# A change to a kernel

A Trainium2 kernel in raw Bass. Each change is traced through the code before it is run; then its result is given, and at the end why.

## The inputs

From the reference program:

~~~python
kernel_name = 'mk_gps_d2_gnn_r16_a26f34'
~~~

The reference program's inputs, by name, type and shape:

~~~text
x: float32 [3125, 256]
src: int32 [100000]
dst: int32 [100000]
edge_weight: float32 [100000]
L0_gnn_W_self: float32 [256, 256]
L0_gnn_W_neighbor: float32 [256, 256]
L0_gnn_bias: float32 [256]
L0_mix_W_qkv: float32 [256, 768]
L0_mix_b_qkv: float32 [768]
L0_mix_W_out: float32 [256, 256]
L0_mix_b_out: float32 [256]
L0_ffn_W1: float32 [256, 1024]
L0_ffn_b1: float32 [1024]
L0_ffn_Wg: float32 [1024, 8]
L0_ffn_bg: float32 [8]
L0_ffn_Wd: float32 [8, 1024, 256]
L0_ffn_bd: float32 [8, 256]
L1_gnn_weight: float32 [256, 256]
L1_gnn_bias: float32 [256]
L1_mix_Wq: float32 [256, 256]
L1_mix_bq: float32 [256]
L1_mix_Wk: float32 [256, 256]
L1_mix_bk: float32 [256]
L1_mix_Wv: float32 [256, 256]
L1_mix_bv: float32 [256]
L1_mix_Wo: float32 [256, 256]
L1_mix_bo: float32 [256]
L1_mix_W1: float32 [256, 1024]
L1_mix_b1: float32 [1024]
L1_mix_W2: float32 [1024, 256]
L1_mix_b2: float32 [256]
L1_mix_ln1_g: float32 [256]
L1_mix_ln1_b: float32 [256]
L1_mix_ln2_g: float32 [256]
L1_mix_ln2_b: float32 [256]
L1_ffn_Wg: float32 [256, 8]
L1_ffn_bg: float32 [8]
L1_ffn_W1: float32 [8, 256, 512]
L1_ffn_b1: float32 [8, 512]
L1_ffn_W2: float32 [8, 512, 256]
L1_ffn_b2: float32 [8, 256]
~~~

## The kernel

This version passes the check below. Parts that the changes do not touch are left out, as marked.

~~~python
import math
from contextlib import ExitStack
import concourse.bass as bass
from concourse import mybir
F32 = mybir.dt.float32
BF16 = mybir.dt.bfloat16
I32 = mybir.dt.int32
ALU = mybir.AluOpType
ACT = mybir.ActivationFunctionType
AX = mybir.AxisListType
# ... lines 11 to 23 stand in the diff
FF = 1024
# ... lines 25 to 27 left out
G = 5
NS = NB // G
# ... lines 30 to 33 left out
ALLP = 2 * N // PT + E0
DT = 20
AA, AB = 2, 4
FOUR, TWO, AG = (0, 2, 3, 4), (2, 3), 3
AC = 2 * len(FOUR)
AP = len(TWO) + AG
AR = NB - AC - AP * (NS - 2)
ds = bass.ds
def take(eng, sem, n=1):
    eng.wait_ge(sem, n)
    eng.sem_clear(sem)
class Chain:
    def __init__(self, eng, sem):
        self.eng, self.sem, self.n = eng, sem, 0
    def __call__(self, ins):
        ins.then_inc(self.sem, 1)
        self.n += 1
        self.eng.wait_ge(self.sem, self.n)
    def restart(self):
        if self.n:
            self.eng.sem_clear(self.sem)
        self.n = 0
def program(nc, a, out):
    ctx = ExitStack()
    with ctx:
        def sb(name, shape, dt=F32):
            return ctx.enter_context(nc.sbuf_tensor(name, shape, dt))
        def sem(name):
            return ctx.enter_context(nc.semaphore(name))
        def pair(name):
            return [sem(name + "0"), sem(name + "1")]
# ... lines 65 to 72 stand in the diff
        agg_rows1 = nc.dram_tensor("agg_rows1", (N, D + 1), F32).ap()
        rows_x = nc.dram_tensor("rows_x", (N, D), F32).ap()
        sorted_in = nc.dram_tensor("sorted_in", (E0 * CAP, D), F32).ap()
        sorted_out = nc.dram_tensor("sorted_out", (ALLP * PT, D), F32).ap()
        tile_min = nc.dram_tensor("tile_min", (TR, TC), F32).ap()
        tile_max = nc.dram_tensor("tile_max", (TR, TC), F32).ap()
# ... lines 79 to 86 stand in the diff
        next_col = sb("next_col", [B, 1])
        zeros = sb("zeros", [B, D])
        region = sb("region", [B, E0])
# ... lines 90 to 108 stand in the diff
        pos_out = sb("pos_out", [B, 2, NB])
        pos_tab = sb("pos_tab", [B, 2, NB], I32)
# ... lines 111 to 147 left out
        def cut(at, n, parts=B):
            return arena[0:parts, at:at + n]
        row_a = cut(0, 2560).rearrange("p (i n) -> p i n", i=G)
# ... lines 151 to 156 left out
        ek = cut(12740, 2560).rearrange("p (i n) -> p i n", i=G)
        v1 = cut(15300, G * 258).rearrange("p (i c n) -> p i c n", i=G, c=2)
# ... lines 159 to 165 stand in the diff
        agg_s = sb("agg_s", [B, G, D + 1])
        kvf = cut(17740, 512, 128)
# ... lines 168 to 174 left out
        blk, blk_i = sb("blk", [NB, 3]), sb("blk_i", [NB, 2], I32)
        st4 = sb("st4", [128, KC, 2])[:, :, :]
# ... lines 177 to 188 stand in the diff
        l_x, l_edge, l_w0, l_wh, l_l1, l_c, l_bc, l_b1 = (
            sem(n) for n in ("x_loaded", "edges_loaded", "w_mix0_loaded", "w_hid0_loaded", "w_layer1_loaded",
                             "w_c_loaded", "biases_c_loaded", "b1_loaded"))
        const_full, edge_f_full, edge_ps_full, edge_ps_free = (
            sem(n) for n in ("consts_made", "edges_as_float", "edge_turn_full", "edge_turn_free"))
# ... lines 194 to 208 stand in the diff
        y_dve, y_free = pair("y_ps_full"), pair("y_ps_free")
        ps_full = sem("ps_stage_full")
        t_full = sem("turned_full")
        v_full = sem("vector_stage_full")
        ht_full = pair("hidden_full")
        act_in2, act_out2 = pair("phi_act_in"), pair("phi_act_out")
        act_in, act_out = sem("act_in"), sem("act_out")
        sums_full = sem("sums_over_nodes_full")
        k4_full, k4_used = sem("key4_full"), sem("keys_used")
        aggt_free, aggs_ready, aggs_in = sem("agg_rows_stored"), sem("step_aggs_stored"), sem("step_aggs_loaded")
        w_full, w_free = pair("expert_w_full"), pair("expert_w_free")
        xa_in, xa_used = sem("x_rows_loaded"), sem("x_rows_used")
        rowa_full, rowa_free, rowa_in, rowa_used = (
            sem(n) for n in ("row_a_full", "row_a_stored", "row_a_loaded", "row_a_used"))
        rowb_full, rowb_free, rowb_in, rowb_used = (
            sem(n) for n in ("row_b_full", "row_b_stored", "row_b_loaded", "row_b_used"))
        q_full, q_free, phi_full = sem("queries1_full"), sem("queries1_stored"), sem("phi_full")
# ... lines 226 to 252 left out
        block = ctx.enter_context(nc.Block())
        @block.sync
        def _(sp):
# ... lines 256 to 258 left out
            def sorted_rows(layer):
                sp.wait_ge(routes_full, layer + 1)
                for e in range(E0):
                    tail = sp.value_load(tail_tab[0:1, e:e + 1], min_val=CAP * e, max_val=CAP * e + N)
                    sp.dma_start(sorted_in[ds(tail, PT), :].rearrange("(i p) d -> p i d", p=B),
                                 zeros[:, :].unsqueeze(1).to_broadcast([B, PT // B, D])).then_inc(tails_stored, 16)
                sp.wait_ge(tails_stored, 16 * E0 * (layer + 1))
                sp.wait_ge((rowx_free, fout_free)[layer], 16)
                sp.wait_ge(scattered, 16 * (NB * (1, 3)[layer] + 1))
                for e in range(E0):
                    n = sp.value_load(pair_tab[0:1, e:e + 1], min_val=1, max_val=MAXP)
                    with sp.Fori(0, n) as t:
                        take(sp, xin_free)
# ... lines 272 to 280 stand in the diff
            sp.dma_start(wqkvs[:, :, 0:3 * D], wview(a["L0_mix_W_qkv"])).then_inc(l_w0, 16)
# ... lines 282 to 290 left out
            sp.wait_ge(minmax_stored, 32)
# ... lines 292 to 298 stand in the diff
            take(sp, blk_full)
            sp.dma_start(block_lo, blk_i[:, 0:1]).then_inc(blk_stored, 16)
# ... lines 301 to 307 stand in the diff
            sp.dma_start(bg_bc[:, :], row(a["L0_ffn_bg"])).then_inc(l_wh, 16)
            for i, n in enumerate("qkv"):
# ... lines 310 to 313 left out
            with sp.Fori(0, NS) as s:
                take(sp, xa_used)
                sp.dma_start(x1, rows(a["x"], s)).then_inc(xa_in, 16)
                sp.dma_start(y, rows(feat0, s)).then_inc(xa_in, 16)
                take(sp, rowa_full)
                sp.dma_start(rows(rows_a, s), row_a).then_inc(rowa_free, 16)
# ... lines 320 to 323 left out
            for g in range(ALLP // 3):
                sp.dma_start(ov[g], zeros[:, :].unsqueeze(1).to_broadcast([B, 6, D])).then_inc(out_filled, 16)
# ... lines 326 to 398 left out
            for j in range(2):
# ... lines 400 to 406 stand in the diff
            pool.memset(ones[:, :], 1.0)
            pool.memset(zeros[:, :], 0.0)
# ... lines 409 to 411 left out
            chain(pool.affine_select(out=ident[:, :], in_=ident[:, :], compare_op=ALU.not_equal, fill=1.0,
                                     base=0, pattern=[[-1, 128]], channel_multiplier=1))
# ... lines 414 to 425 stand in the diff
            take(pool, xg_clear)
            chain(pool.memset(xg[:, :, D:D + 1], 1.0))
# ... lines 428 to 448 stand in the diff
                full = w_full[e % 2]
                if layer == 0:
# ... lines 451 to 456 left out
            def scatter(n, src):
                take(pool, pos_full)
                for k in range(n):
                    for i in range(G):
                        pool.indirect_dma_start(
                            sorted_in, bass.IndirectOffsetOnAxis(ap=pos_cur[:, k, i:i + 1], axis=0),
                            src[:, i, :], None).then_inc(scattered, 16)
            def collect(s, j, dsts):
# ... lines 465 to 468 left out
                for k, dst in enumerate(dsts):
                    for i in range(G):
# ... lines 471 to 491 stand in the diff
                expert_w(0, e)
# ... lines 493 to 498 left out
            with pool.Fori(1, NS) as s:
# ... lines 500 to 517 stand in the diff
            take(pool, sorted_done)
# ... lines 519 to 523 left out
        def _(pe):
            def mm(o, w, r, first, last, check=True):
                return pe.matmul(o, w, r, start=first, stop=last, skip_group_check=not check)
            def zero(ps, cols, start, stop):
                return mm(ps[:, 0:cols], zero_w[:, :], zero_r[:, 0:cols], start, stop, False)
# ... lines 529 to 540 left out
                    pe.sem_clear(t_full)
# ... lines 542 to 548 stand in the diff
                if g >= 2:
# ... lines 550 to 557 stand in the diff
            take(pe, w_prep)
# ... lines 559 to 567 left out
            for c in range(KC):
# ... lines 569 to 588 stand in the diff
                    take(pe, deg_full[j])
                    for t in range(DT):
# ... lines 591 to 617 left out
            def experts(layer, w1, w2, n):
# ... lines 619 to 627 left out
                for e in range(E0):
                    trips = pe.value_load(pair_tab[0:1, e:e + 1], min_val=1, max_val=MAXP)
                    pe.wait_ge(w_full[e % 2], loads(layer, e))
                    with pe.Fori(0, trips):
# ... lines 632 to 640 left out
                        for i in range(2):
                            take(pe, y_free[i])
                            for j in range(n):
                                last = mm(ps_y[i][0:B, 0:D], ht[:, j, B * i:B * i + B], w2(e)[:, j, :],
# ... lines 645 to 653 stand in the diff
                for i in range(G):
# ... lines 655 to 659 left out
                    take(pe, y_free[i % 2])
# ... lines 661 to 667 stand in the diff
                for c in range(KC):
# ... lines 669 to 672 left out
                for i in range(G):
                    for c in range(KC):
# ... lines 675 to 681 stand in the diff
            for r in range(KC):
# ... lines 683 to 694 left out
            zero(ps_kv, NB, True, False)
# ... lines 696 to 702 stand in the diff
                take(pe, v_full)
                turn_rows(agg_s, row_a[:, :, D:2 * D])
# ... lines 705 to 746 left out
            zero(ps_kv, NB, False, True).then_inc(deg_ps_full, 1)
            experts(0, lambda e: w_h, lambda e: wd_sb[e % 2], J0)
            zero(ps_kv, 258, True, False)
# ... lines 750 to 761 stand in the diff
# ... lines 762 to 784 left out
                for i in range(G):
                    take(pe, y_free[i % 2])
                    for j in range(JF):
                        last = mm(ps_y[i % 2][0:B, 0:D], ht[:, j, B * i:B * i + B], w2m[:, j, :], j == 0, j == JF - 1)
                    last.then_inc(y_dve[i % 2], 1)
# ... lines 790 to 796 stand in the diff
                    turned(i)
                    take(pe, y_free[i % 2])
                    for c in range(KC):
# ... lines 800 to 813 stand in the diff
# ... lines 814 to 820 left out
        def _(act):
            chain = Chain(act, act_s)
            def copy_turned(n):
                for i in range(G):
# ... lines 825 to 827 left out
                    act.sem_inc(t_free[i % 2], 1)
# ... lines 829 to 847 left out
            def keep_aggregate(b, ap):
                cols = ap.shape[1]
# ... lines 850 to 859 left out
            def experts(layer, n, b):
# ... lines 861 to 871 left out
                for e in range(E0):
                    trips = act.value_load(pair_tab[0:1, e:e + 1], min_val=1, max_val=MAXP)
                    first = act.value_load(before_tab[0:1, e:e + 1], min_val=e, max_val=ALLP - E0 + e)
                    with act.Fori(0, trips) as t:
# ... lines 876 to 885 left out
                        pair = nc.s_assert_within(act.snap(first + t), 0, ALLP - 1,
                                                  skip_runtime_bounds_check_because="ALLP pairs hold all rows")
# ... lines 888 to 989 left out
        def _(dve):
            chain = Chain(dve, dve_s)
            ts, tt, stt = dve.tensor_scalar, dve.tensor_tensor, dve.scalar_tensor_tensor
# ... lines 993 to 1015 left out
            def norm_rows(dst, src, g=None, beta=None):
# ... lines 1017 to 1022 left out
                if g is not None:
# ... lines 1024 to 1032 stand in the diff
            dv = e_f32[0].rearrange("q (c e) -> q c e", c=TC)
            dve.tensor_reduce(st_min[:, :], dv, AX.X, ALU.min)
            chain(dve.tensor_reduce(st_max[:, :], dv, AX.X, ALU.max))
# ... lines 1036 to 1042 stand in the diff
                if g < 4:
# ... lines 1044 to 1074 left out
            chain(dve.tensor_reduce(blk[:, 0:1], t_val, AX.X, ALU.min))
# ... lines 1076 to 1095 stand in the diff
            chain(dve.tensor_reduce(st4, wq4, AX.X, ALU.add))
# ... lines 1097 to 1114 left out
            dve.sem_inc(setup_done, 1)
# ... lines 1116 to 1145 stand in the diff
            with dve.Fori(0, NS) as s:
# ... lines 1147 to 1149 left out
                for i in range(G):
                    take(dve, h_dve[i % 2])
                    tt(row_b[:, i, 0:512], ps_h[i % 2][0:B, :], bias0[:, 0:512], ALU.add).then_inc(h_free[i % 2], 1)
# ... lines 1153 to 1157 left out
                    if i < G - 1:
                        last.then_inc(y_free[i % 2], 1)
                chain(last)
# ... lines 1161 to 1166 stand in the diff
                chain(tt(st[:, 8, :], st[:, 6, :], st[:, 3, :], ALU.mult))
# ... lines 1168 to 1181 left out
                dve.sem_inc(t_free[0], 1)
# ... lines 1183 to 1188 stand in the diff
            chain(ts(st2[:, 0:2], st2[:, 0:2], 1e-12, None, ALU.max))
# ... lines 1190 to 1197 left out
            dve.sem_inc(y_free[0], 1)
# ... lines 1199 to 1201 left out
            dve.sem_inc(y_free[1], 1)
            take(dve, rowa_free, 16)
            dve.sem_inc(rowa_used, 1)
# ... lines 1205 to 1211 stand in the diff
# ... lines 1212 to 1214 left out
            def degrees(t0):
# ... lines 1216 to 1223 stand in the diff
                pr = ps_t[0][0:B, 0:E0 * G].rearrange("p (i e) -> p i e", i=G)
                chain(tt(lg[:, :, :], pr, cnt[:, :].unsqueeze(1).to_broadcast([B, G, E0]), ALU.add))
                chain(tt(cnt[:, :], cnt[:, :], ps_t[0][0:B, E0 * G:E0 * G + E0], ALU.add))
                dve.sem_inc(t_free[0], 1)
# ... lines 1228 to 1258 left out
            def experts(layer):
                for e in range(E0):
# ... lines 1261 to 1263 left out
                    with dve.Fori(0, trips):
                        take(dve, yout_free, 16)
                        for i in range(2):
                            take(dve, y_dve[i])
                            last = tt(y_out[:, i, :], ps_y[i][0:B, 0:D], be[:, e % 2, :], ALU.add)
                            if i == 0:
                                last.then_inc(y_free[0], 1)
                        chain(last)
                        dve.sem_inc(y_free[1], 1)
# ... lines 1273 to 1280 left out
            def layer0(s, more):
# ... lines 1282 to 1290 stand in the diff
                take(dve, rowx_free, 16)
# ... lines 1292 to 1297 left out
                landed = s * (16 * G) + 16
                dve.wait_ge(scattered, landed if isinstance(s, int) else dve.snap(landed))
# ... lines 1300 to 1327 left out
            def result0(s):
                landed = (s + 1) * (16 * G)
                if not isinstance(s, int):
                    landed = dve.snap(landed)
# ... lines 1332 to 1422 left out
            def mixer(b, stages):
# ... lines 1424 to 1431 stand in the diff
                    take(dve, h_dve[i % 2])
# ... lines 1433 to 1439 left out
                    if i < G - 1:
                        last.then_inc(h_free[i % 2], 1)
                chain(last)
                dve.sem_inc(h_free[0], 1)
# ... lines 1444 to 1458 left out
                dve.sem_inc(rowb_used, 1)
# ... lines 1460 to 1465 stand in the diff
                chain(dve.reciprocal(rs[:, :], sd[:, :]))
# ... lines 1467 to 1471 left out
                landed = s * (32 * G) + 16 * (NB + 1)
                dve.wait_ge(scattered, landed if isinstance(s, int) else dve.snap(landed))
                chain(ts(row_a[:, :, D:2 * D], row_a[:, :, 0:D], 0.0, None, ALU.min))
# ... lines 1475 to 1480 stand in the diff
                chain(stt(out=f_out, in0=row_a[:, :, 0:D], scalar=-1.0, in1=f_out, op0=ALU.add, op1=ALU.add))
                dve.sem_inc(fout_full, 1)
                norm(row_a[:, :, D:2 * D], f_out)
                dve.sem_inc(v_full, 1)
# ... lines 1485 to 1490 stand in the diff
                dve.sem_inc(t_free[0], 1)
# ... lines 1492 to 1513 left out
            def sum_step(p, j, first, last):
# ... lines 1515 to 1518 left out
                landed = (p + 1) * (32 * G) + (16 * NB if j == 0 else 0)
# ... lines 1520 to 1551 left out
~~~

## The check

Each version is built for the chip and then run in the instruction-level simulator with its race detector on. The run must end, and the outputs must be finite and agree with the reference within bounds. A version can fail by a data race, a semaphore race, a deadlock, NaN or inf, wrong values, a read of memory that it has not written, or a refusal by the build. The simulator fills memory that was never written with NaN and refuses most reads of bytes that still belong to an earlier tile.

## Change 1, to the kernel above

~~~diff
--- before.py
+++ after.py
@@ -11,13 +11,16 @@
 N, E, D = 3125, 100000, 256
 B = 125
 NB = N // B
-NT = E // B
 KC = D // 128
-GS, GR = 7, 5
+ET = 128
+TR, TC = 98, 8
+NT = TR * TC
+TRF = 96
+GS, GR = 8, 4
 CH = GS * GR
-NTP = NT + CH
-MAXCH = -(-NT // CH)
-TR, TC = 100, NT // 100
+NTP = NT + CH + 4
+MAXT = NT - CH + 1
+NO_DST, NO_SRC = 8192, N
 H0, E0 = 1024, 8
 H1, E1 = 512, 8
 J0, J1 = H0 // 128, H1 // 128
@@ -65,8 +68,8 @@
         banks = [ctx.enter_context(nc.psum_tensor(f"bank{i}", [128, 512], F32)) for i in range(8)]
         ps_agg, ps_kv = banks[0], banks[7]
         ps_t, ps_h, ps_y = banks[1:3], banks[3:5], banks[5:7]
-        feat0 = nc.dram_tensor("feat0", (N, D), F32).ap()
-        feat1 = nc.dram_tensor("feat1", (N, D), F32).ap()
+        feat0 = nc.dram_tensor("feat0", (N + 1, D), F32).ap()
+        feat1 = nc.dram_tensor("feat1", (N + 1, D), F32).ap()
         rows_a = nc.dram_tensor("rows_a", (N, 2 * D), F32).ap()
         rows_b = nc.dram_tensor("rows_b", (N, 3 * D), F32).ap()
         agg_rows0 = nc.dram_tensor("agg_rows0", (N, D), F32).ap()
@@ -79,8 +82,8 @@
         block_lo = nc.dram_tensor("block_lo", (NB, 1), I32).ap()
         block_n = nc.dram_tensor("block_n", (NB, 1), I32).ap()
         ident = sb("ident", [128, 128])
-        iota = sb("iota", [B, B])
-        base = sb("base", [B, NB])
+        iota = sb("iota", [ET, B])
+        base = sb("base", [ET, NB])
         base_col = sb("base_col", [NB, 1])
         ones = sb("ones", [128, B])
         upper = sb("upper", [B, B])
@@ -90,19 +93,19 @@
         pair_at = sb("pair_at", [B, MAXP])
         zero_w = sb("zero_w", [1, 128], BF16)
         zero_r = sb("zero_r", [1, 512], BF16)
-        dst_f = sb("dst_f", [B, NTP])
-        w_f = sb("w_f", [B, NTP])
-        src_i = sb("src_i", [B, NTP], I32)
+        dst_f = sb("dst_f", [ET, NTP])
+        w_f = sb("w_f", [ET, NTP])
+        src_i = sb("src_i", [ET, NTP], I32)
         lo_tab = sb("lo_tab", [1, NB], I32)
-        n_tab = sb("n_tab", [1, NB], I32)
-        cum_tab = sb("cum_tab", [1, NB + 1], I32)
-        cum_f = sb("cum_f", [1, NB + 1])
-        n_f = sb("n_f", [1, NB])
-        idx_cur = sb("idx_cur", [B, CH], I32)
-        dst_cur = sb("dst_cur", [B, CH])
-        w_cur = sb("w_cur", [B, CH])
-        xg = sb("xg", [B, CH, D + 1])
-        oh = sb("oh", [B, CH, B])
+        tail_n = sb("tail_n", [1, NB], I32)
+        idx_cur = [sb(f"idx_cur{j}", [ET, CH], I32) for j in range(2)]
+        idx_tail = sb("idx_tail", [ET, 1], I32)
+        dst_cur = sb("dst_cur", [ET, CH])
+        w_cur = sb("w_cur", [ET, CH])
+        dst_tail = sb("dst_tail", [ET, 1])
+        w_tail = sb("w_tail", [ET, 1])
+        xg = sb("xg", [ET, CH + 1, D + 1])
+        oh = sb("oh", [ET, CH + 1, B])
         inv_out = sb("inv_out", [B, NB])
         pos_f = sb("pos_f", [B, 2, NB])
         pos_up = sb("pos_up", [B, 2, NB])
@@ -159,7 +162,7 @@
         t4f = cut(12740, 512, 128)
         bv_rows = cut(13252, 250, 128).rearrange("p (c n) -> p c n", c=2)
         sums = [(x1, y, row_a[:, :, 0:D], f_out),
-                tuple(xg[:, G * k:G * k + G, 0:D] for k in range(4))]
+                tuple(xg[0:B, G * k:G * k + G, 0:D] for k in range(4))]
         x_big = cut(0, 6400).rearrange("p (b d) -> p b d", b=NB)
         agg_t = sb("agg_t", [B, D + 1])
         b_tmp = agg_t[:, 0:D]
@@ -177,12 +180,14 @@
         st2 = sb("st2", [128, 2])
         def scratch(rows, at, n):
             return xg[0:rows, at:at + n, :].rearrange("p a b -> p (a b)")
-        e_i32 = [scratch(TR, 4 * i, 4)[:, 0:TC * B].bitcast(I32) for i in range(2)]
-        e_f32 = [scratch(TR, 8 + 4 * i, 4)[:, 0:TC * B] for i in range(3)]
-        src_hi, src_lo = cut(8960, NT), cut(2560, NT)
-        oh_lo = [cut(2560 + NT + i * (DT * B // 2), DT * B // 2).bitcast(BF16)
+        e_i32 = [scratch(TR, 4 * i, 4)[:, 0:TC * ET].bitcast(I32) for i in range(2)]
+        e_f32 = [scratch(TR, 8 + 4 * i, 4)[:, 0:TC * ET] for i in range(3)]
+        e_rows = (e_i32[0], e_i32[1], e_f32[2])
+        ND = 40 * DT
+        src_hi, src_lo = cut(8960, ND, ET), cut(2560, ND, ET)
+        oh_lo = [cut(2560 + ND + i * (DT * B // 2), DT * B // 2, ET).bitcast(BF16)
                  .rearrange("p (t l) -> p t l", t=DT) for i in range(2)]
-        oh_hi = [cut(18300 + i * (DT * NB // 2), DT * NB // 2).bitcast(BF16)
+        oh_hi = [cut(18300 + i * (DT * NB // 2), DT * NB // 2, ET).bitcast(BF16)
                  .rearrange("p (t l) -> p t l", t=DT) for i in range(2)]
         range_t = scratch(NB, 0, 16)
         t_min, t_max, t_msk, t_val, t_iot = (range_t[:, NT * i:NT * i + NT] for i in range(5))
@@ -194,15 +199,21 @@
         minmax_full, minmax_stored, minmax_loaded, tile_iota, scratch_free, tabs_full = (
             sem(n) for n in ("tile_range_made", "tile_range_stored", "tile_range_loaded", "tile_numbers_made",
                              "edge_rows_free", "edge_tables_made"))
-        blk_full, blk_stored, blk_loaded, cum_full = (
-            sem(n) for n in ("block_range_made", "block_range_stored", "block_range_loaded", "chunk_sums_made"))
+        blk_full, blk_stored, blk_loaded, tabs_ready = (
+            sem(n) for n in ("block_range_made", "block_range_stored", "block_range_loaded", "block_tables_ready"))
+        edge_pad, pads_stored = sem("edge_rows_padded"), sem("pad_rows_stored")
         feat0_full, feat0_stored = sem("feat0_made"), sem("feat0_stored")
         deg_full, deg_free, deg_ps_full = pair("degree_onehot_full"), pair("degree_onehot_free"), sem("degree_counted")
         xg_clear, w_prep, w_prep_ps, w_prep2, setup_done = (
             sem(n) for n in ("gather_buffer_clear", "w_prep", "w_prep_ps", "w_prep2", "setup_done"))
         xg_full = [sem(f"rows_full{k}") for k in range(GR)]
         xg_free = [sem(f"rows_free{k}") for k in range(GR)]
-        oh_full, oh_free, idx_full = sem("onehot_full"), sem("onehot_free"), sem("indices_full")
+        oh_full = [sem(f"onehot_full{k}") for k in range(GR)]
+        oh_free = [sem(f"onehot_free{k}") for k in range(GR)]
+        idx_full, tail_idx = sem("indices_full"), sem("tail_index_full")
+        tail_full, tail_free = sem("tail_rows_full"), sem("tail_rows_free")
+        tail_oh_full, tail_oh_free = sem("tail_onehot_full"), sem("tail_onehot_free")
+        pool_s = sem("pool_steps")
         agg_full, agg_free = sem("agg_ps_full"), sem("agg_ps_free")
         t_act, t_free = pair("turned_ps_full"), pair("turned_ps_free")
         h_act, h_dve, h_free = pair("hidden_ps_full"), pair("proj_ps_full"), pair("hidden_ps_free")
@@ -272,9 +283,14 @@
                         sp.dma_start(x_in, pair_rows(sorted_in, e, t)).then_inc(xin_full, 16)
                 take(sp, xin_free)
                 sp.dma_start(x_in, pair_rows(sorted_in, 0, 0)).then_inc(xin_full, 16)
-            for i, n in enumerate(("dst", "src")):
-                sp.dma_start(e_i32[i], a[n].rearrange("(q n) -> q n", q=TR)).then_inc(l_edge, 16)
-            sp.dma_start(e_f32[2], a["edge_weight"].rearrange("(q n) -> q n", q=TR)).then_inc(l_edge, 16)
+            row_n = TC * ET
+            for e_r, n in zip(e_rows, ("dst", "src", "edge_weight")):
+                sp.dma_start(e_r[0:TRF, :], a[n][0:TRF * row_n].rearrange("(q n) -> q n", q=TRF)).then_inc(l_edge, 16)
+            sp.wait_ge(edge_pad, 1)
+            for e_r, n in zip(e_rows, ("dst", "src", "edge_weight")):
+                sp.dma_start(e_r[TRF:TRF + 1, :], a[n][TRF * row_n:(TRF + 1) * row_n].unsqueeze(0)).then_inc(l_edge, 16)
+                sp.dma_start(e_r[TRF + 1:TR, 0:E - (TRF + 1) * row_n],
+                             a[n][(TRF + 1) * row_n:E].unsqueeze(0)).then_inc(l_edge, 16)
             xv = a["x"].rearrange("(b p) d -> p b d", p=B)
             for i in range(5):
                 sp.dma_start(x_big[:, 5 * i:5 * i + 5, :], xv[:, 5 * i:5 * i + 5, :]).then_inc(l_x, 16)
@@ -292,7 +308,7 @@
             take(sp, tabs_full)
             sp.dma_start(t_min, tile_min.rearrange("q c -> (q c)").partition_broadcast(NB)).then_inc(minmax_loaded, 16)
             sp.dma_start(t_max, tile_max.rearrange("q c -> (q c)").partition_broadcast(NB)).then_inc(minmax_loaded, 16)
-            fv = feat0.rearrange("(b p) d -> p b d", p=B)
+            fv = feat0[0:N, :].rearrange("(b p) d -> p b d", p=B)
             for i in range(NS):
                 sp.wait_ge(feat0_full, i + 1)
                 sp.dma_start(fv[:, G * i:G * i + G, :], x_big[:, G * i:G * i + G, :]).then_inc(feat0_stored, 16)
@@ -301,7 +317,7 @@
             sp.dma_start(block_n, blk_i[:, 1:2]).then_inc(blk_stored, 16)
             sp.wait_ge(blk_stored, 32)
             sp.dma_start(lo_tab[:, :], block_lo.rearrange("b o -> o b")).then_inc(blk_loaded, 16)
-            sp.dma_start(n_tab[:, :], block_n.rearrange("b o -> o b")).then_inc(blk_loaded, 16)
+            sp.dma_start(tail_n[:, :], block_n.rearrange("b o -> o b")).then_inc(blk_loaded, 16)
             sp.dma_start(w_h[:, :, :], wview(a["L0_ffn_W1"])).then_inc(l_wh, 16)
             sp.dma_start(wn[:, :, :], wview(a["L0_gnn_W_neighbor"])).then_inc(l_wh, 16)
             sp.dma_start(wg[:, :, :], a["L0_ffn_Wg"].rearrange("(j p) e -> p j e", p=128)).then_inc(l_wh, 16)
@@ -400,7 +416,12 @@
                 sp.wait_ge(sum_free[j], 16)
         @block.gpsimd
         def _(pool):
-            chain = Chain(pool, idx_full)
+            chain = Chain(pool, pool_s)
+            rest = slice(E - (TRF + 1) * TC * ET, TC * ET)
+            pool.memset(e_i32[0][TRF:TR, rest], NO_DST)
+            pool.memset(e_i32[1][TRF:TR, rest], NO_SRC)
+            chain(pool.memset(e_f32[2][TRF:TR, rest], 0.0))
+            pool.sem_inc(edge_pad, 1)
             chain(pool.memset(ident[:, :], 0.0))
             pool.memset(zero_w[:, :], 0.0)
             pool.memset(zero_r[:, :], 0.0)
@@ -414,12 +435,14 @@
             pool.iota(iota[:, :], [[1, B]], base=0, channel_multiplier=0, allow_small_or_imprecise_dtypes=True)
             pool.iota(base[:, :], [[B, NB]], base=0, channel_multiplier=0, allow_small_or_imprecise_dtypes=True)
             chain(pool.iota(base_col[:, :], [[1, 1]], base=0, channel_multiplier=B, allow_small_or_imprecise_dtypes=True))
-            pool.memset(dst_f[:, NT:], -1.0)
+            pool.memset(dst_f[:, NT:], float(NO_DST))
             pool.memset(w_f[:, NT:], 0.0)
-            chain(pool.memset(src_i[:, NT:], 0))
+            chain(pool.memset(src_i[:, NT:], NO_SRC))
             chain.restart()
             pool.sem_inc(const_full, 1)
             pool.dma_start(sorted_in[0:1, :], zeros[0:1, :]).then_inc(scattered, 16)
+            for f in (feat0, feat1):
+                pool.dma_start(f[N:N + 1, :], zeros[0:1, :]).then_inc(pads_stored, 16)
             take(pool, scratch_free)
             pool.iota(t_iot, [[1, NT]], base=0, channel_multiplier=0,
                       allow_small_or_imprecise_dtypes=True).then_inc(tile_iota, 1)
@@ -428,21 +451,32 @@
             chain.restart()
             pool.wait_ge(feat0_stored, 80)
             pool.wait_ge(blk_loaded, 32)
-            def gather(b, feat):
-                n = pool.value_load(n_tab[0:1, ds(b, 1)], min_val=1, max_val=MAXCH)
-                lo = pool.value_load(lo_tab[0:1, ds(b, 1)], min_val=0, max_val=NT - 1)
+            pool.wait_ge(pads_stored, 32)
+            def indices(g):
+                lo = pool.value_load(lo_tab[0:1, g % NB:g % NB + 1], min_val=0, max_val=NT - 1)
+                pool.tensor_copy(idx_cur[g % 2][:, :], src_i[:, ds(lo, CH)]).then_inc(idx_full, 1)
+            def gather(layer, b, feat):
+                g = layer * NB + b
+                lo = pool.value_load(lo_tab[0:1, b:b + 1], min_val=0, max_val=NT - 1)
+                n = pool.value_load(tail_n[0:1, b:b + 1], min_val=1, max_val=MAXT)
+                take(pool, idx_full)
+                for k in range(GR):
+                    take(pool, xg_free[k])
+                    if k == GR - 1 and g + 1 < 2 * NB:
+                        indices(g + 1)
+                    for s in range(GS * k, GS * k + GS):
+                        pool.indirect_dma_start(
+                            xg[:, s, 0:D], None, feat,
+                            bass.IndirectOffsetOnAxis(ap=idx_cur[g % 2][:, s:s + 1], axis=0)).then_inc(xg_full[k], 16)
                 with pool.Fori(0, n) as c:
-                    t0 = nc.s_assert_within(pool.snap(lo + c * CH), 0, NT - 1,
-                                            skip_runtime_bounds_check_because="a block's chunks start inside its span")
-                    for k in range(GR):
-                        take(pool, xg_free[k])
-                        pool.tensor_copy(idx_cur[:, GS * k:GS * k + GS],
-                                         src_i[:, ds(t0 + GS * k, GS)]).then_inc(idx_full, 1)
-                        take(pool, idx_full)
-                        for s in range(GS * k, GS * k + GS):
-                            pool.indirect_dma_start(
-                                xg[:, s, 0:D], None, feat,
-                                bass.IndirectOffsetOnAxis(ap=idx_cur[:, s:s + 1], axis=0)).then_inc(xg_full[k], 16)
+                    at = nc.s_assert_within(pool.snap(lo + c + CH), 0, NTP - 1,
+                                            skip_runtime_bounds_check_because="a block's last tile lies inside the table")
+                    take(pool, tail_free)
+                    pool.tensor_copy(idx_tail[:, :], src_i[:, ds(at, 1)]).then_inc(tail_idx, 1)
+                    take(pool, tail_idx)
+                    pool.indirect_dma_start(
+                        xg[:, CH, 0:D], None, feat,
+                        bass.IndirectOffsetOnAxis(ap=idx_tail[:, 0:1], axis=0)).then_inc(tail_full, 16)
             def expert_w(layer, e):
                 if layer or e >= 2:
                     take(pool, w_free[e % 2])
@@ -471,21 +505,15 @@
                         pool.indirect_dma_start(
                             dst[:, i, :], None, sorted_out,
                             bass.IndirectOffsetOnAxis(ap=pos_get[j][:, k, i:i + 1], axis=0)).then_inc(got[j], 16)
-            with pool.Fori(0, AA * NS) as b:
-                gather(b, feat0)
+            indices(0)
+            for b in range(AA * NS):
+                gather(0, b, feat0)
             for e in range(2):
                 expert_w(0, e)
-            with pool.Fori(AA * NS, AA * NS + AB) as b:
-                gather(b, feat0)
-            with pool.Fori(0, NS - 3) as s:
-                gather(s * AB + (AA * NS + AB), feat0)
-                scatter(1, y)
-                with pool.Fori(1, AB) as i:
-                    gather(s * AB + (AA * NS + AB) + i, feat0)
-            gather(AA * NS + AB * (NS - 2), feat0)
-            scatter(1, y)
-            with pool.Fori(AA * NS + AB * (NS - 2) + 1, NB) as b:
-                gather(b, feat0)
+            for b in range(AA * NS, NB):
+                gather(0, b, feat0)
+                if b >= AA * NS + AB and (b - AA * NS) % AB == 0:
+                    scatter(1, y)
             scatter(1, y)
             scatter(1, y)
             for e in range(2, E0):
@@ -500,18 +528,14 @@
                 collect(s, 0, (y,))
                 feat1_landed()
             feat1_landed()
-            with pool.Fori(0, AC + AP) as b:
-                gather(b, feat1)
+            for b in range(AC + AP):
+                gather(1, b, feat1)
             for e in range(2):
                 expert_w(1, e)
-            with pool.Fori(1, NS - 2) as p:
-                gather(p * AP + AC, feat1)
-                scatter(2, row_a[:, :, D:2 * D])
-                with pool.Fori(1, AP) as i:
-                    gather(p * AP + AC + i, feat1)
-            for b in range(AC + AP * (NS - 2), NB):
-                gather(b, feat1)
-                scatter(2, row_a[:, :, D:2 * D])
+            for b in range(AC + AP, NB):
+                gather(1, b, feat1)
+                if b < AC + AP * (NS - 2) and (b - AC) % AP == 0 or b >= AC + AP * (NS - 2):
+                    scatter(2, row_a[:, :, D:2 * D])
             scatter(2, row_a[:, :, D:2 * D])
             for e in range(2, E1):
                 expert_w(1, e)
@@ -542,7 +566,7 @@
             def at(k, i):
                 return t4[:, k, B * i:B * i + B]
             pe.wait_ge(const_full, 1)
-            for s in xg_free + [oh_free, agg_free] + t_free + h_free + y_free:
+            for s in xg_free + oh_free + [tail_free, tail_oh_free, agg_free] + t_free + h_free + y_free:
                 pe.sem_inc(s, 1)
             take(pe, edge_f_full)
             for g in range(6):
@@ -550,8 +574,8 @@
                     pe.wait_ge(edge_ps_free, g - 1)
                 ps = ps_h[g % 2]
                 for c in range(4):
-                    last = pe.transpose(ps[0:B, TR * c:TR * c + TR],
-                                        e_f32[g // 2][:, B * (4 * (g % 2) + c):B * (4 * (g % 2) + c + 1)],
+                    last = pe.transpose(ps[0:ET, TR * c:TR * c + TR],
+                                        e_f32[g // 2][:, ET * (4 * (g % 2) + c):ET * (4 * (g % 2) + c + 1)],
                                         ident[0:TR, 0:TR])
                 last.then_inc(edge_ps_full, 1)
             pe.wait_ge(l_w0, 112)
@@ -569,20 +593,23 @@
                 last = mm(ps_t[0][0:B, 0:D], bv_rows[:, c, :], wo[:, c, :], c == 0, c == KC - 1)
             last.then_inc(w_prep_ps, 1)
             take(pe, setup_done)
-            def aggregate(b, cols, before):
-                first = pe.value_load(cum_tab[0:1, ds(b, 1)], min_val=0, max_val=MAXCH * NB)
-                n = pe.value_load(n_tab[0:1, ds(b, 1)], min_val=1, max_val=MAXCH)
+            def aggregate(b, cols):
+                n = pe.value_load(tail_n[0:1, ds(b, 1)], min_val=1, max_val=MAXT)
                 take(pe, agg_free)
-                zero(ps_agg, cols, True, False)
-                with pe.Fori(0, n) as c:
-                    take(pe, oh_full)
-                    landed = pe.snap((before + first + c + 1) * (16 * GS))
-                    for k in range(GR):
-                        pe.wait_ge(xg_full[k], landed)
-                        for s in range(GS * k, GS * k + GS):
-                            last = mm(ps_agg[0:B, 0:cols], oh[:, s, :], xg[:, s, 0:cols], False, False, False)
-                        last.then_inc(xg_free[k], 1)
-                    zero(ps_agg, cols, False, False).then_inc(oh_free, 1)
+                for k in range(GR):
+                    take(pe, oh_full[k])
+                    take(pe, xg_full[k], 16 * GS)
+                    for s in range(GS * k, GS * k + GS):
+                        last = mm(ps_agg[0:B, 0:cols], oh[:, s, :], xg[:, s, 0:cols], s == 0, False, False)
+                        if k and s == GS * k:
+                            last.then_inc(oh_free[k - 1], 1)
+                    last.then_inc(xg_free[k], 1)
+                with pe.Fori(0, n):
+                    take(pe, tail_oh_full)
+                    take(pe, tail_full, 16)
+                    mm(ps_agg[0:B, 0:cols], oh[:, CH, :], xg[:, CH, 0:cols], False, False, False).then_inc(tail_free, 1)
+                    zero(ps_agg, cols, False, False).then_inc(tail_oh_free, 1)
+                zero(ps_agg, cols, False, False).then_inc(oh_free[GR - 1], 1)
                 zero(ps_agg, cols, False, True).then_inc(agg_full, 1)
             def degrees():
                 for j in range(2):
@@ -645,9 +672,9 @@
                                           j == 0, j == n - 1)
                             last.then_inc(y_dve[i], 1)
                 take(pe, t_full)
-            take(pe, cum_full)
+            take(pe, tabs_ready)
             zero(ps_kv, 512, True, False)
-            zero(ps_agg, 2, True, True)
+            zero(ps_agg, D + 1, True, True)
             with pe.Fori(0, NS) as s:
                 take(pe, v_full)
                 turn_rows(y)
@@ -661,7 +688,7 @@
                     for c in range(KC):
                         last = mm(ps_y[i % 2][0:B, :], at(c, i), wqkvs[:, c, 512:1024], c == 0, c == 1)
                     last.then_inc(y_dve[i % 2], 1)
-                aggregate(s * AA, D, 0)
+                aggregate(s * AA, D)
                 take(pe, k4_full)
                 take(pe, v_full)
                 take(pe, t_free[0])
@@ -675,7 +702,7 @@
                         last = mm(ps_kv[:, D * c:D * c + D], ek[:, i, 128 * c:128 * c + 128], f_out[:, i, :],
                                   False, False, False)
                 last.then_inc(k4_used, 1)
-                aggregate(s * AA + 1, D, 0)
+                aggregate(s * AA + 1, D)
             zero(ps_kv, 512, False, True).then_inc(sums_full, 1)
             take(pe, v_full)
             take(pe, y_free[0])
@@ -696,7 +723,7 @@
             def layer0(s, more):
                 def agg(i):
                     if i < more:
-                        aggregate(s * AB + AA * NS + i, D, 0)
+                        aggregate(s * AB + AA * NS + i, D)
                     if more:
                         degrees()
                 agg(0)
@@ -750,12 +777,11 @@
             with pe.Fori(0, NS):
                 project1()
             zero(ps_kv, 258, False, True).then_inc(sums_full, 1)
-            total = pe.value_load(cum_tab[0:1, NB:NB + 1], min_val=NB, max_val=MAXCH * NB)
             pe.wait_ge(l_c, 16 * 7)
             def mixer(b, stages):
                 def agg(i):
                     if i in stages:
-                        aggregate(b + stages.index(i), D + 1, total)
+                        aggregate(b + stages.index(i), D + 1)
                 agg(0)
                 take(pe, v_full)
                 turn_rows(row_b[:, :, 2 * D:3 * D])
@@ -790,7 +816,7 @@
                 agg(4)
             def graph(b, n):
                 if n:
-                    aggregate(b, D + 1, total)
+                    aggregate(b, D + 1)
                 take(pe, v_full)
                 turn_rows(agg_s)
                 for i in range(G):
@@ -800,14 +826,14 @@
                         last = mm(ps_y[i % 2][0:B, 0:D], at(c, i), wn[:, c, :], c == 0, c == 1)
                     last.then_inc(y_dve[i % 2], 1)
                 if n > 1:
-                    aggregate(b + 1, D + 1, total)
+                    aggregate(b + 1, D + 1)
                 take(pe, v_full)
                 turn_rows(row_a[:, :, D:2 * D])
                 for i in range(G):
                     turned(i)
                 gates(lambda j, i: at(j, i), KC)
                 if n > 2:
-                    aggregate(b + 2, D + 1, total)
+                    aggregate(b + 2, D + 1)
                 ranks()
             with pe.Fori(0, 2) as s:
                 mixer(s * len(FOUR), FOUR)
@@ -1024,9 +1050,9 @@
                     chain(tt(dst, dst, across(g), ALU.mult))
                     chain(tt(dst, dst, across(beta), ALU.add))
             dve.wait_ge(const_full, 1)
-            ts(upper[:, :], iota[:, :], next_col[:, 0:1], None, ALU.is_ge)
+            ts(upper[:, :], iota[0:B, :], next_col[:, 0:1], None, ALU.is_ge)
             dve.tensor_copy(cnt[:, :], region[:, :])
-            dve.wait_ge(l_edge, 48)
+            dve.wait_ge(l_edge, 144)
             dve.tensor_copy(e_f32[0], e_i32[0])
             chain(dve.tensor_copy(e_f32[1], e_i32[1]))
             dve.sem_inc(edge_f_full, 1)
@@ -1036,7 +1062,7 @@
             dve.sem_inc(minmax_full, 1)
             for g in range(6):
                 dve.wait_ge(edge_ps_full, g + 1)
-                ps = ps_h[g % 2][0:B, 0:4 * TR].rearrange("p (c q) -> p c q", c=4)
+                ps = ps_h[g % 2][0:ET, 0:4 * TR].rearrange("p (c q) -> p c q", c=4)
                 c0 = 4 * (g % 2)
                 view = lambda t: t[:, 0:NT].rearrange("p (q c) -> p c q", c=TC)[:, c0:c0 + 4, :]
                 chain(dve.tensor_copy(view((dst_f, src_i, w_f)[g // 2]), ps))
@@ -1076,20 +1102,13 @@
             chain(ts(blk[:, 2:3], blk[:, 0:1], 9000.0, None, ALU.is_lt))
             chain(tt(blk[:, 0:1], blk[:, 0:1], blk[:, 2:3], ALU.mult))
             chain(tt(blk[:, 1:2], blk[:, 1:2], blk[:, 0:1], ALU.subtract))
-            chain(ts(t_msk[:, 0:MAXCH], t_iot[:, 0:MAXCH], float(CH), float(CH), ALU.mult, ALU.add))
-            chain(ts(t_msk[:, 0:MAXCH], t_msk[:, 0:MAXCH], blk[:, 1:2], None, ALU.is_le))
-            chain(dve.tensor_reduce(blk[:, 2:3], t_msk[:, 0:MAXCH], AX.X, ALU.add))
-            chain(ts(blk[:, 1:2], blk[:, 2:3], 1.0, None, ALU.add))
+            chain(ts(blk[:, 1:2], blk[:, 1:2], 1.0 - CH, 1.0, ALU.add, ALU.max))
             chain(dve.tensor_copy(blk_i[:, 0:2], blk[:, 0:2]))
             dve.sem_inc(blk_full, 1)
             chain.restart()
             dve.sem_inc(xg_clear, 1)
             dve.wait_ge(blk_loaded, 32)
-            chain(dve.memset(cum_f[:, :], 0.0))
-            chain(dve.tensor_copy(n_f[:, :], n_tab[:, :]))
-            chain(dve.tensor_tensor_scan(cum_f[:, 1:NB + 1], ones[0:1, 0:NB], n_f[:, :], 0.0, ALU.mult, ALU.add))
-            chain(dve.tensor_copy(cum_tab[:, :], cum_f[:, :]))
-            dve.sem_inc(cum_full, 1)
+            dve.sem_inc(tabs_ready, 1)
             dve.wait_ge(l_w0, 112)
             dve.sem_inc(w_prep, 1)
             wq4 = wqkvs[:, :, 0:512].rearrange("p c (h n) -> p c h n", h=2)
@@ -1116,30 +1135,44 @@
             dve.sem_inc(xa_used, 1)
             chain.restart()
             def onehots(b, weighted):
-                n = dve.value_load(n_tab[0:1, ds(b, 1)], min_val=1, max_val=MAXCH)
                 lo = dve.value_load(lo_tab[0:1, ds(b, 1)], min_val=0, max_val=NT - 1)
                 chain.restart()
-                with dve.Fori(0, n) as c:
-                    t0 = nc.s_assert_within(dve.snap(lo + c * CH), 0, NT - 1,
-                                            skip_runtime_bounds_check_because="a block's chunks start inside its span")
-                    take(dve, oh_free)
-                    if weighted:
-                        dve.tensor_copy(w_cur[:, :], w_f[:, ds(t0, CH)])
-                    chain(ts(dst_cur[:, :], dst_f[:, ds(t0, CH)], base[:, ds(b, 1)], None, ALU.subtract))
-                    for s in range(CH):
+                if weighted:
+                    dve.tensor_copy(w_cur[:, :], w_f[:, ds(lo, CH)])
+                chain(ts(dst_cur[:, :], dst_f[:, ds(lo, CH)], base[:, ds(b, 1)], None, ALU.subtract))
+                for k in range(GR):
+                    take(dve, oh_free[k])
+                    for s in range(GS * k, GS * k + GS):
                         if weighted:
                             last = ts(oh[:, s, :], iota[:, :], dst_cur[:, s:s + 1], w_cur[:, s:s + 1],
                                       ALU.is_equal, ALU.mult)
                         else:
                             last = ts(oh[:, s, :], iota[:, :], dst_cur[:, s:s + 1], None, ALU.is_equal)
-                    last.then_inc(oh_full, 1)
+                    last.then_inc(oh_full[k], 1)
+                chain.restart()
+            def tails(b, weighted):
+                lo = dve.value_load(lo_tab[0:1, ds(b, 1)], min_val=0, max_val=NT - 1)
+                n = dve.value_load(tail_n[0:1, ds(b, 1)], min_val=1, max_val=MAXT)
+                chain.restart()
+                with dve.Fori(0, n) as c:
+                    at = nc.s_assert_within(dve.snap(lo + c + CH), 0, NTP - 1,
+                                            skip_runtime_bounds_check_because="a block's last tile lies inside the table")
+                    take(dve, tail_oh_free)
+                    if weighted:
+                        dve.tensor_copy(w_tail[:, :], w_f[:, ds(at, 1)])
+                    chain(ts(dst_tail[:, :], dst_f[:, ds(at, 1)], base[:, ds(b, 1)], None, ALU.subtract))
+                    if weighted:
+                        ts(oh[:, CH, :], iota[:, :], dst_tail[:, 0:1], w_tail[:, 0:1],
+                           ALU.is_equal, ALU.mult).then_inc(tail_oh_full, 1)
+                    else:
+                        ts(oh[:, CH, :], iota[:, :], dst_tail[:, 0:1], None, ALU.is_equal).then_inc(tail_oh_full, 1)
                     chain.restart()
             def wide(t):
                 return t.unsqueeze(2).to_broadcast([B, G, 8])
             def first_max(src, mask):
                 chain(dve.tensor_reduce(st[:, 1, :], src, AX.X, ALU.max))
                 chain(tt(mask, src, wide(st[:, 1, :]), ALU.is_ge))
-                chain(stt(out=mask, in0=mask, scalar=-8.0, in1=iota[:, 0:8].unsqueeze(1).to_broadcast([B, G, 8]),
+                chain(stt(out=mask, in0=mask, scalar=-8.0, in1=iota[0:B, 0:8].unsqueeze(1).to_broadcast([B, G, 8]),
                           op0=ALU.mult, op1=ALU.add))
                 chain(dve.tensor_reduce(st[:, 2, :], mask, AX.X, ALU.min))
                 chain(tt(mask, mask, wide(st[:, 2, :]), ALU.is_equal))
@@ -1161,6 +1194,7 @@
                 dve.sem_inc(y_free[0], 1)
                 dve.sem_inc(act_in, 1)
                 chain(tt(row_a[:, :, 0:D], row_a[:, :, 0:D], x1, ALU.add))
+                tails(s * AA, True)
                 take(dve, act_out)
                 chain(ts(st[:, 4:6, :], st[:, 0:2, :], 1e-7, None, ALU.add))
                 chain(dve.reciprocal(st[:, 6:8, :], st[:, 4:6, :]))
@@ -1183,6 +1217,7 @@
                 take(dve, k4_used)
                 dve.sem_inc(xa_used, 1)
                 onehots(s * AA + 1, True)
+                tails(s * AA + 1, True)
             take(dve, sums_full)
             dve.sem_inc(loop_a_done, 1)
             root()
@@ -1205,7 +1240,7 @@
             dve.wait_ge(l_wh, 64)
             dve.wait_ge(l_l1, 16 * 7)
             big = 12582912.0
-            chain(dve.tensor_copy(src_lo, src_i[:, 0:NT]))
+            chain(dve.tensor_copy(src_lo, src_i[:, 0:ND]))
             chain(ts(src_hi, src_lo, 1.0 / B, 0.004 - 0.5, ALU.mult, ALU.add))
             chain(ts(src_hi, src_hi, big, -big, ALU.add, ALU.add))
             chain(stt(out=src_lo, in0=src_hi, scalar=-float(B), in1=src_lo, op0=ALU.mult, op1=ALU.add))
@@ -1216,8 +1251,8 @@
                 for j in range(2):
                     take(dve, deg_free[j])
                     for o, dig, n in ((oh_lo[j], src_lo, B), (oh_hi[j], src_hi, NB)):
-                        last = tt(o, iota[:, 0:n].unsqueeze(1).to_broadcast([B, DT, n]),
-                                  dig[:, ds(t0 + j * DT, DT)].unsqueeze(2).to_broadcast([B, DT, n]), ALU.is_equal)
+                        last = tt(o, iota[:, 0:n].unsqueeze(1).to_broadcast([ET, DT, n]),
+                                  dig[:, ds(t0 + j * DT, DT)].unsqueeze(2).to_broadcast([ET, DT, n]), ALU.is_equal)
                     last.then_inc(deg_full[j], 1)
             def positions(s, masks):
                 take(dve, ps_full)
@@ -1282,9 +1317,13 @@
                 def hots(i):
                     if 0 < i < more or i == AB == more:
                         onehots(s * AB + AA * NS + i, True)
+                    if 0 < i < more:
+                        tails(s * AB + AA * NS + i, True)
                 def degs(i):
                     if more:
                         degrees(s * (10 * DT) + i * (2 * DT))
+                if more:
+                    tails(s * AB + AA * NS, True)
                 degs(0)
                 take(dve, rowa_in, 32)
                 dve.sem_inc(v_full, 1)
@@ -1424,8 +1463,11 @@
                 def hots(i):
                     if i in stages[1:]:
                         onehots(b + stages.index(i), False)
-                    elif i == stages[-1] + 1:
+                    if i in stages:
+                        tails(b + stages.index(i), False)
+                    if i == stages[-1] + 1:
                         onehots(b + len(stages), False)
+                hots(0)
                 take(dve, rowb_in, 16)
                 dve.sem_inc(v_full, 1)
                 for i in range(G):
@@ -1460,6 +1502,8 @@
                 hots(5)
                 chain.restart()
             def graph(s, b, n):
+                if n:
+                    tails(b, False)
                 take(dve, aggs_in, 32)
                 chain(ts(sd[:, :], agg_s[:, :, D], 1.0, None, ALU.max))
                 root()
@@ -1475,6 +1519,7 @@
                 dve.sem_inc(act_in, 1)
                 if n > 1:
                     onehots(b + 1, False)
+                    tails(b + 1, False)
                 take(dve, act_out)
                 chain(stt(out=row_a[:, :, 0:D], in0=row_a[:, :, 0:D], scalar=0.0, in1=row_a[:, :, D:2 * D],
                           op0=ALU.max, op1=ALU.add))
@@ -1485,6 +1530,7 @@
                 dve.sem_inc(rowx_used, 1)
                 if n > 2:
                     onehots(b + 2, False)
+                    tails(b + 2, False)
                 take(dve, ps_full)
                 pg = ps_t[0][0:B, 0:8 * G].rearrange("p (i e) -> p i e", i=G)
                 chain(tt(lg[:, :, :], pg, bg_bc[:, :].unsqueeze(1).to_broadcast([B, G, 8]), ALU.add))
~~~

### Trace

1. Hunks in order.
- Constants: tiles of ET=128 edges, TR=98, TC=8, NT=784, CH=32 in 4 groups of 8, NTP=820, MAXT=753.
- feat0/feat1 gain row 3125; `iota`, `base` and the edge tables get 128 partitions.
- `idx_cur` is doubled; tail buffers and a 33rd slot in `xg`/`oh` are added.
- Scratch views are resized; ND=800.
- Semaphores become per group, plus `tail_*`, `pool_s`, `edge_pad`, `pads_stored`.
- Edge load: 96 full rows, then rows 96 and 97 after `edge_pad`.
- Pool: pads, `indices`, `gather` with a tail loop, loops unrolled in Python.
- PE: `aggregate` without `cum_tab`. DVE: tail counts, `onehots`, `tails`, placed in loop A, `layer0`, `mixer`, `graph`.

2. Edge rows. A row holds 1024 edges. 96 rows hold 98304, row 96 ends at 99328, and row 97 holds 672. `rest` is 672:1024, memset on partitions 96:98 before `edge_pad`. Row 96's DMA overwrites its own `rest` columns after `sp.wait_ge(edge_pad, 1)`, and row 97's writes 0:672. Nine DMAs give 144, which DVE awaits. Every byte of 98x1024 is written. A scratch of 4 slots is 1028 wide, so 1024 fits.

3. Transposes. Four outputs of 98 columns make 392 of 512 in a bank, on 128 partitions. `view` places tile q*8+c, matching `tile_min` in (q, c) order. Columns 784:820 are memset to NO_DST, NO_SRC and 0.

4. Do pad edges disturb the ranges? Real edges end at tile 781.25. Tiles 782 and 783 have minimum 8192, above every block. Tile 781 has a true minimum and maximum 8192, which can only lengthen a span. The one-hot compares 8192-base with 0..124 and gives zero. The gathered row 3125 is zeros from `pads_stored`, awaited at 32, so no NaN enters through 0 times garbage. Index 3125 lies inside 3126 rows.

5. Tail count. `max(last-first+1-32, 1)`: spans of 32 or 33 tiles give 1, 34 gives 2. Tiles lo..lo+31 are the main part and lo+32+c the tail, so none is doubled or missed. The furthest read with lo=783 is `ds(783,32)`, ending at 815, then column 815; 820 exist. A tail tile outside the span holds no edge of the block.

6. Degrees. `degs` reads 4 steps x 200 columns = 800 = ND, 16 of them pads. src 3125 gives 25.0+0.004-0.5=24.504, rounded to 25, and `oh_hi` compares only 0..24. No count is added. The arena regions keep their former widths (old NT was also 800). The matmul of `degrees` is left out.

7. Index buffers. For block g, `indices(g+1)` runs after `take(pool, xg_free[3])` and overwrites the buffer of g-1. Is g-1 still being gathered? `xg_free[3]` of g-1 follows PE's takes of all four `xg_full`, each at 128, so all 32 DMAs landed. `idx_full` is 1, taken at the next gather, and never incremented twice. At g=24 the copy uses `lo_tab[0]` for layer 1; g=49 makes none. `idx_tail` is rewritten only after `tail_free`, itself after PE saw `tail_full` at 16.

8. Semaphore clears. PE clears `oh_full[k]` and `xg_full[k]` before the matmuls that give `oh_free[k]` and `xg_free[k]`. The next increments depend on those. `oh_free[0..2]` come from the first matmul of group k+1; the Trainium skill (TensorE: Matmul & The Clock Gate) says matmuls complete in program order. `oh_free[3]` comes after the tail loop. Initial increments cover all these names.

9. `dst_cur` and `w_cur` are now written before any `take(dve, oh_free[k])`. Could the previous block's one-hots still be reading them? Each `onehots(b+1)` in the printed order follows `tails(b)`, whose `chain(ts(dst_tail...))` waits on a later instruction of the same queue. The one-hots are finished before that wait passes, since the skill's PSUM page calls the VectorE queue strict FIFO. The unchained `w_cur` copy precedes the chained subtract, so its data is covered likewise. `w_tail` and `dst_tail` are written after `tail_oh_free`.

10. PSUM. The opening matmul has start on s==0 only, in group 0, over 125 partitions. The zero matmuls touch 128. Partitions 125..127 of all 257 columns were set by `zero(ps_agg, D + 1, True, True)`, so adding or overwriting there yields zero. The later zero matmuls add zero elsewhere.

11. Deadlock: `onehots(b+1)` needs `oh_free[3]` of b, hence `tails(b)` must come first. Loop A: `tails(2s)`, then `onehots(2s+1)`, `tails(2s+1)`. The site of `onehots(2s)` is left out. Layer 0: `tails(10+4s)` opens the step, hots 1..3 pair both, hots(4) makes the next one-hots; the call with more=3 ends at block 24. Mixer FOUR: tails(b) at 0, pairs at 2, 3, 4, one-hots at 5. TWO: tails at 2, pair at 3, one-hots at 4. Graph: tails(b) first, pairs after. PE's calls have the same order. With n=2, DVE waits for PE inside the same block, and PE needs nothing DVE issues later in the printed order.

12. Scatters. Layer 0, old: after 14, 18, 22, then two. New: `(b-10)%4==0` from 14 gives 14, 18, 22. Layer 1, old: 13, 18, 23, 24, then one; new the same. With n=2 at block 14, pool needs PE in `aggregate(14)`; `layer0(1)` begins with that aggregate and with `tails(14)`, before the `scattered` wait. `graph` likewise places `tails(b)` before its wait.

13. `tails` calls `chain.restart()` where the count may be nonzero. All chained steps were already awaited, and it leaves n=0, so loop trips agree.

14. Build. `xg` and `oh` shrink from 35 slots to 33; 12 more semaphores arrive net. Partition starts 0 and 96 serve the Pool memset. Printed uses of `iota` with 125-row operands are sliced `0:B`. Unrolling adds many `value_load` calls; register supply is not visible.

15. Weighing: no printed line yields a fault. The riskiest new access is the early overwrite of `dst_cur`, closed by the chained subtract in `tails`. Residual risk is the unseen place of `onehots(s * AA)` and registers. The forecast is a pass.

Verdict before the run: it passes the check (chance of passing: 79 in 100).

### Result

The version deadlocked.

~~~text
DeadlockException: Deadlock detected!
simulate(): machine quiescent with 5 timeline(s) still parked — deadlock:
  The program has branches, so an instruction said to be still to come may never run.
  Core 0: PL is stuck at I-1663 (DMACopy, kernel.py:468): it waits for descriptor-ring space: Sem138 is 0 and must be >= 384.
  Core 0: PE is stuck at I-9935 (ISA, kernel.py:47): rows_full1 (Sem137) is 96 and must be >= 128. PL I-1663 (DMACopy, kernel.py:468) would add 16, but PL is stuck at it; 369 more instructions would add to it.
  Core 0: ACT is stuck at I-14687 (ISA, kernel.py:47): agg_ps_full (Sem159) is 0 and must be >= 1. PE I-9876 (Matmult, kernel.py:550) adds 1 on each pass of its loop, and PE is stuck in that loop at I-9935; 19 more instructions would add to it.
  Core 0: DVE is stuck at I-17270 (ISA, kernel.py:47): onehot_free0 (Sem148) is 0 and must be >= 1. PE I-9830 (Matmult, kernel.py:550) adds 1 on each pass of its loop, and PE is stuck in that loop at I-9935; 19 more instructions would add to it.
  Core 0: SP is stuck at I-135 (ISA, kernel.py:47): row_a_full (Sem198) is 0 and must be >= 1. DVE I-17425 (EventSemaphore, just before kernel.py:47) adds 1 on each pass of its loop, and DVE is stuck in that loop at I-17270.
~~~

## Trying a fix

PL at I-1663 waits for ring space until Sem138 reaches 384; PE waits for `rows_full1`, at 96 of 128. `xg_full` is declared in one list, so Sem138 is `rows_full2`. 369 of its 400 adders remain, so PL is at the 31st: block 3, slot 14. 384 is 3*128, a running total over blocks 0 to 2, but `take(pe, xg_full[k], 16 * GS)` clears the count after each block, so 384 never comes. The old `landed` wait never cleared it. PE starves, then the other engines. `take(pe, tail_full, 16)` repeats the slip. This repair keeps both counts running, so PE is given block totals and, for tails, prefix sums of `tail_n`; the removed `cum_tab` supplies them. Changing only the main groups would leave the tail ring entries unreachable.

~~~diff
--- before.py
+++ after.py
@@ -99,4 +99,7 @@
         lo_tab = sb("lo_tab", [1, NB], I32)
         tail_n = sb("tail_n", [1, NB], I32)
+        cum_tab = sb("cum_tab", [1, NB + 1], I32)
+        cum_f = sb("cum_f", [1, NB + 1])
+        n_f = sb("n_f", [1, NB])
         idx_cur = [sb(f"idx_cur{j}", [ET, CH], I32) for j in range(2)]
         idx_tail = sb("idx_tail", [ET, 1], I32)
@@ -594,10 +597,14 @@
             last.then_inc(w_prep_ps, 1)
             take(pe, setup_done)
-            def aggregate(b, cols):
+            def aggregate(b, cols, blocks=0, before=0):
+                first = pe.value_load(cum_tab[0:1, ds(b, 1)], min_val=0, max_val=MAXT * NB)
                 n = pe.value_load(tail_n[0:1, ds(b, 1)], min_val=1, max_val=MAXT)
                 take(pe, agg_free)
+                landed = (b + (blocks + 1)) * (16 * GS)
+                if not isinstance(b, int):
+                    landed = pe.snap(landed)
                 for k in range(GR):
                     take(pe, oh_full[k])
-                    take(pe, xg_full[k], 16 * GS)
+                    pe.wait_ge(xg_full[k], landed)
                     for s in range(GS * k, GS * k + GS):
                         last = mm(ps_agg[0:B, 0:cols], oh[:, s, :], xg[:, s, 0:cols], s == 0, False, False)
@@ -605,7 +612,7 @@
                             last.then_inc(oh_free[k - 1], 1)
                     last.then_inc(xg_free[k], 1)
-                with pe.Fori(0, n):
+                with pe.Fori(0, n) as c:
                     take(pe, tail_oh_full)
-                    take(pe, tail_full, 16)
+                    pe.wait_ge(tail_full, pe.snap((before + first + c + 1) * 16))
                     mm(ps_agg[0:B, 0:cols], oh[:, CH, :], xg[:, CH, 0:cols], False, False, False).then_inc(tail_free, 1)
                     zero(ps_agg, cols, False, False).then_inc(tail_oh_free, 1)
@@ -778,9 +785,10 @@
                 project1()
             zero(ps_kv, 258, False, True).then_inc(sums_full, 1)
+            total = pe.value_load(cum_tab[0:1, NB:NB + 1], min_val=NB, max_val=MAXT * NB)
             pe.wait_ge(l_c, 16 * 7)
             def mixer(b, stages):
                 def agg(i):
                     if i in stages:
-                        aggregate(b + stages.index(i), D + 1)
+                        aggregate(b + stages.index(i), D + 1, NB, total)
                 agg(0)
                 take(pe, v_full)
@@ -817,5 +825,5 @@
             def graph(b, n):
                 if n:
-                    aggregate(b, D + 1)
+                    aggregate(b, D + 1, NB, total)
                 take(pe, v_full)
                 turn_rows(agg_s)
@@ -827,5 +835,5 @@
                     last.then_inc(y_dve[i % 2], 1)
                 if n > 1:
-                    aggregate(b + 1, D + 1)
+                    aggregate(b + 1, D + 1, NB, total)
                 take(pe, v_full)
                 turn_rows(row_a[:, :, D:2 * D])
@@ -834,5 +842,5 @@
                 gates(lambda j, i: at(j, i), KC)
                 if n > 2:
-                    aggregate(b + 2, D + 1)
+                    aggregate(b + 2, D + 1, NB, total)
                 ranks()
             with pe.Fori(0, 2) as s:
@@ -1109,4 +1117,8 @@
             dve.sem_inc(xg_clear, 1)
             dve.wait_ge(blk_loaded, 32)
+            chain(dve.memset(cum_f[:, :], 0.0))
+            chain(dve.tensor_copy(n_f[:, :], tail_n[:, :]))
+            chain(dve.tensor_tensor_scan(cum_f[:, 1:NB + 1], ones[0:1, 0:NB], n_f[:, :], 0.0, ALU.mult, ALU.add))
+            chain(dve.tensor_copy(cum_tab[:, :], cum_f[:, :]))
             dve.sem_inc(tabs_ready, 1)
             dve.wait_ge(l_w0, 112)
~~~

Both counts now only rise, so every ring target is reached once its rows land. The next increments stay ordered behind `xg_free[k]` or `tail_free`, hence behind PE's waits. Block order on Pool and PE agrees, so the totals match. The three tables are smaller than the slots given up in `xg` and `oh`. New risks are PE registers for `landed`, `first` and `total`, the larger static bound of the tail wait, and later blocks that the run never reached. A pass is somewhat likelier than not. Chance of passing: 68 in 100.

The patched version passed the check.

The run confirms that running totals on `xg_full` and `tail_full` end the deadlock; the patched version was not run on a chip. The patch cures the fault and keeps the change's tiles, groups and tail loop. It gives up the clears of the two counts and the removal of `cum_tab`, whose scan and loads return. The main and tail waits were not tested apart, so the need for the tail half rests on the reading of the code. The 369 adders that the try counts belong to `rows_full1`, not to `rows_full2`, and the stuck DMA is one more; 400 less 370 leaves 30 done, so block 3, slot 14 stands.

## Why change 1 failed

The deciding rule comes from the message and from the old kernel: a Pool DMA may wait for descriptor-ring space on an earlier DMA's semaphore, and the target it waits for is a running total. A clear by another engine, here through `eng.sem_clear(sem)` in `take`, does not lower that target. Before the change, `pe.wait_ge(xg_full[k], landed)` left the counts uncleared. Harm on a chip is unclear; not run.

The trace in hindsight. Step 8 stopped short. It noted that "PE clears `oh_full[k]` and `xg_full[k]`" and checked only that the next increments follow the clear. It treated PE's `take` as the only wait on `xg_full`, although these are DMA semaphores. The printed diff held the warning: the old lines used `before + first + c + 1` and kept `cum_tab` for that sum. The change dropped both, and no step asked why they existed. Someone who knew the ring-space rule could have seen the stall.

Step 11 looked for deadlock only among the waits written in the kernel. Step 7 used the counts of `xg_full` and `tail_full` for buffer reuse only.

Step 15's "no printed line yields a fault" was false: `take(pe, xg_full[k], 16 * GS)` is printed. The two residual risks that step 15 named, the unseen place of `onehots(s * AA)` and the registers, did not show in the patched version's run.

To carry over. When a change clears a Pool DMA's semaphore, check whether a later Pool DMA's wait for descriptor-ring space still needs the running total.
